# Decoder layer: diagonal self-attention, cross-attention and gated feed-forward over batches

A Trainium2 kernel in raw Bass, and a series of changes to it. Each change is traced through the code, then its result is given.

The preamble loads the weights, folds each head's query and key weights into one matrix (`qk_self`, `qk_cross`) with matmuls through `ps_s`, and folds the value bias into `bo_all`. For each batch, `self_part` weights the values by the diagonal of a causal softmax, `cross_part` attends to a context split into high and low parts, and a gated feed-forward block follows. The first `self_part` stands outside the loop; inside `Fori(1, B)` the previous batch's output projection and feed-forward are interleaved with the next batch's `self_part`. The tensor engine writes PSUM banks `ps_s`, `ps_t`, `ps_o` and `ps_m`, and the scalar and vector engines read them; `vals` first stages weights and later holds the value rows. Explicit semaphores such as `fold_mm`, `fold_cp` and `logit_mm`, with thresholds computed from group, batch or head, order the engines.

## The inputs

The reference program's inputs, by name, type and shape:

~~~text
x: float32 [4, 256, 128]
ctx_1024: float32 [4, 1601, 128]
L0_attn_P_q: float32 [16, 128, 64]
L0_attn_P_k: float32 [16, 128, 64]
L0_attn_P_v: float32 [16, 128, 64]
L0_attn_P_o: float32 [16, 128, 64]
L0_xattn_Wq: float32 [128, 1024]
L0_xattn_bq: float32 [1024]
L0_xattn_Wk: float32 [128, 1024]
L0_xattn_bk: float32 [1024]
L0_xattn_Wv: float32 [128, 1024]
L0_xattn_bv: float32 [1024]
L0_xattn_Wo: float32 [1024, 128]
L0_xattn_bo: float32 [128]
L0_xattn_ln_gamma: float32 [128]
L0_xattn_ln_beta: float32 [128]
L0_ffn_w_gate: int32 [384, 128]
L0_ffn_w_up: int32 [384, 128]
L0_ffn_w_down: int32 [128, 384]
~~~

## The kernel

This version passes the check below. Parts that the changes do not touch are left out, as marked.

~~~python
from contextlib import ExitStack
import concourse.bass as bass
from concourse import mybir
ALU = mybir.AluOpType
ACT = mybir.ActivationFunctionType
AX = mybir.AxisListType
F32 = mybir.dt.float32
F32R = mybir.dt.float32r
BF16 = mybir.dt.bfloat16
I32 = mybir.dt.int32
EPS = 1e-5
MASKED = -1e30
def decoder_layer(nc, x, ctx_t, pq_t, pk_t, pv, po, wq_t, wk_t, wq, wk, bq, bk, wv, bv, wo, bo, gamma, beta,
                  w_gate_t, w_up_t, w_down_t, out):
    B, SQ, D = x.shape
    SK = ctx_t.shape[2]
    DK, H = pq_t.shape[0], pq_t.shape[1]
    HV = wv.shape[1]
    P = 128
    QT = SQ // P
    NP = H // 2
    NC = HV // P
    KT = -(-SK // P)
    KL = SK - (KT - 1) * P
    CH = 4
    CW = SK // CH
    CL = SK - (CH - 1) * CW
    SKP = SK + SK % 2
    HID = w_gate_t.shape[1]
    HT = HID // P
    TEMP = 1.0 / float(DK) ** 0.5
    SHARP = float(DK) ** 0.5
    NU = H * QT
    NJ = NP * QT
    TG = -(-KT // 4)
    N_REST = 10
    NV = KT * 2
    with ExitStack() as ctx:
        def sb(name, shape, dt=F32):
            return ctx.enter_context(nc.sbuf_tensor(name, shape, dt))
        def pb(name, shape):
            return ctx.enter_context(nc.psum_tensor(name, shape, F32))
        def sem(name):
            return ctx.enter_context(nc.semaphore(name))
        w_pv = sb("w_pv", [P, HV])
        w_po = sb("w_po", [P, NC, D])
        w_wo = sb("w_wo", [P, NC, D])
        wv_hi = sb("wv_hi", [P, HV], F32R)
        wv_lo = sb("wv_lo", [P, HV], F32R)
        qk_self = sb("qk_self", [P, H, D])
        qk_cross = sb("qk_cross", [P, H, D])
        qbias = sb("qbias", [P, H])
        ub = sb("ub", [P, H])
        t0 = sb("t0", [P, H])
        bv_c = sb("bv_c", [P, NC])
        bo_in = sb("bo_in", [P, D])
        bo_all = sb("bo_all", [P, D])
        gamma_all = sb("gamma_all", [P, D])
        beta_all = sb("beta_all", [P, D])
# ... lines 60 to 88 left out
        wdiag = sb("wdiag", [P, QT, H])
        o_self_t = sb("o_self_t", [P, NC, P])
        tterm = sb("tterm", [P, QT, H])
        tterm8 = sb("tterm8", [P, QT, H])
# ... lines 93 to 97 left out
        ebias = sb("ebias", [P, 2])
        probs = sb("probs", [P, 2, SK])
        sums = sb("sums", [P, 8, 3])
        sum1 = sb("sum1", [P, 2])
        rsum = sb("rsum", [P, 2])
        rwide = sb("rwide", [P, 2, DK])
        o_self = probs[:, :, 0:HV]
        probs_t = sb("probs_t", [P, 2, 2, KT, P])
        wide_wq, wide_wk, wide_bq, wide_bk = (
            probs_t[:, :, :, :, :].rearrange("p j a i q -> p (j a i q)")[:, i * HV:(i + 1) * HV] for i in range(4))
        rt = sb("rt", [P, P])
        attn_t = sb("attn_t", [P, NP, SQ])
        y = sb("y", [P, QT, D])
        h_e = sb("h_e", [P, HT, SQ])
        h_act = sb("h_act", [P, HT, SQ])
        fin = sb("fin", [P, QT, D])
        stage = vals[:, :, :].rearrange("p k v -> p (k v)")
        st_pq, st_pk, st_wq, st_wk = (
            stage[0:DK, i * H * D:(i + 1) * H * D].rearrange("p (h d) -> p h d", h=H) for i in range(4))
        w_wv = stage[:, 4 * H * D:4 * H * D + HV]
        ints = stage[:, 4 * H * D + HV:4 * H * D + HV + 3 * HID].bitcast(I32)
        gate_int, up_int = ints[:, 0:HID], ints[:, HID:2 * HID]
        down_int = ints[:, 2 * HID:3 * HID].rearrange("p (c d) -> p c d", c=HT)
        bv_wide = stage[:, 4 * H * D + HV + 3 * HID:4 * H * D + 2 * HV + 3 * HID].rearrange("p (c n) -> p c n", c=NC)
        ps_s = pb("ps_s", [P, CH, 512])
        ps_t = [pb("ps_t0", [P, 512]), pb("ps_t1", [P, 512])]
        ps_o = pb("ps_o", [P, 512])
        ps_m = pb("ps_m", [P, 512])
        ps_h = [ps_o, ps_m]
        w_self = sem("w_self")
        w_cross = sem("w_cross")
        w_bias = sem("w_bias")
        bias_mul = sem("bias_mul")
        w_in = sem("w_in")
        x_got = sem("x_got")
        ctx_got = sem("ctx_got")
        out_put = sem("out_put")
        consts = sem("consts")
        fold_mm = sem("fold_mm")
        bias_done = sem("bias_done")
        fold_cp = sem("fold_cp")
        prep = sem("prep")
        dve_step = sem("dve_step")
        wvhi_done = sem("wvhi_done")
        ctxhi_done = sem("ctxhi_done")
        ctxlo_done = sem("ctxlo_done")
# ... lines 144 to 186 left out
        PRE_STEPS = 3
        FIRST_STEPS, SELF_STEPS, CROSS_STEPS, TAIL_STEPS = 2, 20, 129, 22
        NX = 3
        AV_CUT = (KT + 1) // 2
        V_HEAD = [0, 0] + [1] * (H - 2)
        V_OUT = (2, 1, 2, 3)
        V_ROWS, V_SCORES = 1, 1
        LAST_HIDDEN = 11
        assert sum(V_HEAD) + sum(V_OUT) + V_ROWS + V_SCORES + 2 == NV
        def batches(eng, self_part, cross_part, tail):
            self_part(0, False)
            with eng.Fori(1, B) as b:
                cross_part(b - 1, b)
                self_part(b, True)
            cross_part(B - 1, None)
            tail(B - 1)
        def v_bank(k):
            return ps_s[:, 2 + k % 2, :] if k < NV - 2 else (ps_o, ps_m)[k - (NV - 2)][:, :]
        @block.sync
        def _(sp):
            def load(s, dst, src):
                sp.dma_start(dst, src).then_inc(s, 16)
            def load_x(b):
                sp.dma_start(x_in[:, :, :], x[b].rearrange("(t p) d -> p t d", p=P)).then_inc(x_got, 16)
            def load_ctx(b):
                sp.dma_start(ctx_raw[:, 0:SK], ctx_t[b]).then_inc(ctx_got, 16)
            load_x(0)
            load(w_self, st_pq, pq_t)
            load(w_self, st_pk, pk_t)
            load(w_cross, st_wq, wq_t)
            load(w_cross, st_wk, wk_t)
            load(w_cross, w_wv, wv)
            load_ctx(0)
            rest = [
                (w_pv[:, :], pv), (w_po[:, :, :], po.rearrange("(c p) d -> p c d", p=P)),
                (w_wo[:, :, :], wo.rearrange("(c p) d -> p c d", p=P)),
                (bv_c[:, :], bv), (bo_in[:, :], bo.partition_broadcast(P)),
                (gamma_all[:, :], gamma.partition_broadcast(P)), (beta_all[:, :], beta.partition_broadcast(P)),
                (gate_int, w_gate_t), (up_int, w_up_t), (down_int, w_down_t.rearrange("(c p) d -> p c d", p=P)),
            ]
            assert len(rest) == N_REST
            for dst, src in rest:
                load(w_in, dst, src)
            for dst, src in ((wide_wq, wq), (wide_wk, wk), (wide_bq, bq.partition_broadcast(P)),
                             (wide_bk, bk.partition_broadcast(P))):
                load(w_bias, dst, src)
            with sp.Fori(1, B) as b:
                sp.wait_ge(x1_done, b)
                load_x(b)
                sp.wait_ge(ctxlo_done, b)
                load_ctx(b)
        @block.gpsimd
        def _(pool):
            pool.memset(ident[:, :], 0.0).then_inc(consts, 1)
            pool.memset(mask_b[:, :], 0.0).then_inc(consts, 1)
            pool.memset(nhalf[:, :], -0.5)
            pool.memset(ctx_raw[:, SK:SKP], 0.0)
            pool.wait_ge(consts, 2)
            pool.affine_select(out=ident[:, :], in_=ident[:, :], compare_op=ALU.not_equal, fill=1.0, base=0,
                               pattern=[[-1, P]], channel_multiplier=1).then_inc(consts, 1)
            pool.affine_select(out=mask_b[:, :], in_=mask_b[:, :], compare_op=ALU.is_ge, fill=MASKED, base=0,
                               pattern=[[-1, P]], channel_multiplier=1).then_inc(consts, 1)
            pool.wait_ge(consts, 4)
            pool.tensor_copy(ident_b[:, :], ident[:, :]).then_inc(consts, 1)
            pool.wait_ge(var_done, 1)
            pool.tensor_tensor(rstd[:, :], var[:, :], nhalf[:, :], ALU.pow).then_inc(rstd_done, 1)
            pool.wait_ge(w_bias, 64)
            pool.tensor_tensor(wide_wk, wide_wk, wide_bq, ALU.mult).then_inc(bias_mul, 1)
            pool.tensor_tensor(wide_wq, wide_wq, wide_bk, ALU.mult).then_inc(bias_mul, 1)
            pool.wait_ge(bias_mul, 2)
            pool.tensor_tensor(wide_bq, wide_bq, wide_bk, ALU.mult).then_inc(bias_mul, 1)
            with pool.Fori(1, 4 * B) as k:
                pool.wait_ge(var_done, k + 1)
                pool.tensor_tensor(rstd[:, :], var[:, :], nhalf[:, :], ALU.pow).then_inc(rstd_done, 1)
        @block.tensor
        def _(pe):
            pe.wait_ge(consts, 5)
            for g in range(8):
                pe.wait_ge(w_self if g < 4 else w_cross, 32 if g < 4 else 48)
                wa, wb = (st_pq, st_pk) if g < 4 else (st_wq, st_wk)
                for j in range(4):
                    h = 4 * (g % 4) + j
                    if g >= 4 and j == 0:
                        pe.wait_ge(fold_cp, g - 3)
                    mm = pe.matmul(ps_s[:, g % 4, j * D:(j + 1) * D], wa[:, h, :], wb[:, h, :], start=True, stop=True)
                mm.then_inc(fold_mm, 1)
            pe.wait_ge(prep, 2)
            pe.wait_ge(w_in, 16 * N_REST)
            for c in range(NC):
                mm = pe.matmul(ps_m[:, 0:D], bv_wide[:, c, :], w_wo[:, c, :], start=(c == 0), stop=(c == NC - 1))
            mm.then_inc(fold_mm, 1)
            pe.wait_ge(fold_cp, 9)
            pe.wait_ge(wvhi_done, 1)
            def transpose_rows(k, b):
                pe.wait_ge(xn_done[k], b + 1)
                for t in range(QT):
                    mm = pe.transpose(ps_m[:, t * P:(t + 1) * P], xn[k][:, t, :], ident[:, :])
                mm.then_inc(xt_mm[k], 1)
            def project_out(b):
                pe.wait_ge(attn_done, b * NJ + NJ)
                for t in range(QT):
                    for c in range(NP):
                        mm = pe.matmul(ps_o[:, t * P:(t + 1) * P], attn_t[:, c, t * P:(t + 1) * P], w_wo[:, c, :],
                                       start=(c == 0), stop=(c == NP - 1))
                mm.then_inc(y_mm, 1)
            def gate_up(b, c):
                bank = ps_h[c % 2]
                if c == 0:
                    pe.wait_ge(xt_cp[2], b + 1)
                if c >= 2:
                    pe.wait_ge(hact_done, b * HT + (c - 1))
                pe.matmul(bank[:, 0:SQ], gate_w[:, c * P:(c + 1) * P], xt[2][:, :], start=True, stop=True)
                pe.matmul(bank[:, SQ:2 * SQ], up_w[:, c * P:(c + 1) * P], xt[2][:, :], start=True,
                          stop=True).then_inc(ffn_mm, 1)
            def down(b):
                pe.wait_ge(hact_done, b * HT + HT)
                for t in range(QT):
                    for c in range(HT):
                        mm = pe.matmul(ps_o[:, t * P:(t + 1) * P], h_act[:, c, t * P:(t + 1) * P], down_w[:, c, :],
                                       start=(c == 0), stop=(c == HT - 1))
                mm.then_inc(down_mm, 1)
            def tail(b):
                project_out(b)
                transpose_rows(2, b)
                for c in range(HT):
                    gate_up(b, c)
                down(b)
            def values(b, first, n):
                for k in range(first, first + n):
                    i, half = k // 2, k % 2
                    rows = P if i < KT - 1 else KL
                    keys, cols = slice(i * P, i * P + rows), slice(half * 512, half * 512 + 512)
                    if k == 0:
                        pe.wait_ge(ctxhi_done, b + 1)
# ... lines 321 to 325 left out
                    if k == NV - 1:
                        pe.wait_ge(qlo_done, b * NP + 1)
                    dst = v_bank(k)[0:rows, :]
                    pe.matmul(dst, ctx_hi[:, keys], wv_hi[:, cols], start=True, stop=False)
                    pe.matmul(dst, ctx_hi[:, keys], wv_lo[:, cols], start=False, stop=False)
                    pe.matmul(dst, ctx_lo[:, keys], wv_hi[:, cols], start=False, stop=True).then_inc(v_mm, 1)
            def self_q(b, p, follows):
                if p >= 2:
                    pe.wait_ge(qs_cp, b * NP + (p - 1))
                elif follows:
                    pe.wait_ge(pt_act if p == 0 else pt_dve, b * NU * 2)
                for a in range(2):
                    mm = pe.matmul(ps_t[p % 2][:, a * SQ:(a + 1) * SQ], qk_self[:, 2 * p + a, :], xt[0][:, :],
                                   start=True, stop=True)
                mm.then_inc(qs_mm, 1)
            def self_part(b, follows):
                if not follows:
                    transpose_rows(0, b)
                    pe.wait_ge(xt_cp[0], b + 1)
                    self_q(b, 0, follows)
                for h in range(H):
                    if h % 2 == 0 and h // 2 + 1 < NP:
                        self_q(b, h // 2 + 1, follows)
                    values(b, sum(V_HEAD[:h]), V_HEAD[h])
                    pe.wait_ge(qs_cp, b * NP + (h // 2 + 1))
                    if h >= 2:
                        pe.wait_ge(es_done, b * H + (h - 1))
                    q = qs[:, (h // 2) % 2, (h % 2) * SQ:(h % 2 + 1) * SQ]
                    bank = ps_s[:, h % 2, :]
                    pe.matmul(bank[:, 0:P], q[:, 0:P], xt[0][:, 0:P], start=True, stop=False)
                    pe.matmul(bank[:, 0:P], ident_b[:, :], mask_b[:, :], start=False, stop=True)
                    pe.matmul(bank[:, P:P + SQ], q[:, P:SQ], xt[0][:, :], start=True, stop=False)
                    pe.matmul(bank[:, 2 * P:3 * P], ident_b[:, :], mask_b[:, :], start=False,
                              stop=True).then_inc(logit_mm, 1)
                    if follows and h == 1:
                        project_out(b - 1)
                    if follows and h == 5:
                        transpose_rows(2, b - 1)
                    if follows and h == 6:
                        gate_up(b - 1, 0)
                        gate_up(b - 1, 1)
                    if follows and h == LAST_HIDDEN:
                        gate_up(b - 1, 2)
                def self_values(t):
                    if t == 0:
                        pe.wait_ge(qs_cp, b * NP + NP)
                    else:
                        pe.wait_ge(os_done, b * QT + t)
                    for n in range(2):
                        mm = pe.matmul(ps_t[n][:, :], xt[0][:, t * P:(t + 1) * P], w_pv[:, n * 512:(n + 1) * 512],
                                       start=True, stop=True)
                    mm.then_inc(vs_mm, 1)
                def turn_self(t):
                    pe.wait_ge(os_done, b * QT + (t + 1))
                    if t == 0:
                        pe.wait_ge(es_done, b * H + H)
                    for c in range(NC):
                        mm = pe.transpose(ps_s[:, c // 4, (c % 4) * P:(c % 4 + 1) * P],
                                          o_self[:, t, c * P:(c + 1) * P], ident[:, :])
                    mm.then_inc(ot_mm, 1)
                def project_self(t):
                    pe.wait_ge(ot_cp, b * QT + (t + 1))
                    if t == 0 and follows:
                        pe.wait_ge(fin_done, b)
                    for c in range(NC):
                        mm = pe.matmul(ps_o[:, t * P:(t + 1) * P], o_self_t[:, c, :], w_po[:, c, :],
                                       start=(c == 0), stop=(c == NC - 1))
                    mm.then_inc(ys_mm, 1)
                self_values(0)
                values(b, sum(V_HEAD) + sum(V_OUT[:0]), V_OUT[0])
                if follows:
                    down(b - 1)
                turn_self(0)
                self_values(1)
                values(b, sum(V_HEAD) + sum(V_OUT[:1]), V_OUT[1])
                project_self(0)
                turn_self(1)
                values(b, sum(V_HEAD) + sum(V_OUT[:2]), V_OUT[2])
                project_self(1)
                values(b, sum(V_HEAD) + sum(V_OUT[:3]), V_OUT[3])
            def cross_part(b, nxt):
                transpose_rows(1, b)
# ... lines 408 to 410 left out
                for t in range(QT):
                    mm = pe.matmul(ps_o[:, t * H:(t + 1) * H], xt[1][:, t * P:(t + 1) * P], ub[:, :],
                                   start=True, stop=True)
                mm.then_inc(t_mm, 1)
                def cross_q(p):
                    for a in range(2):
                        mm = pe.matmul(ps_m[:, a * SQ:(a + 1) * SQ], qk_cross[:, 2 * p + a, :], xt[1][:, :],
                                       start=True, stop=True)
                    mm.then_inc(q_mm, 1)
                def scores(u):
                    p, t, a = u // 4, u // 2 % 2, u % 2
                    at = a * SQ + t * P
                    hi, lo = q_hi[:, p % 2, at:at + P], q_lo[:, p % 2, at:at + P]
                    pe.wait_ge(qhi_done, b * NP + (p + 1))
                    pe.wait_ge(qlo_done, b * NP + (p + 1))
                    if u == 0:
                        pe.wait_ge(v_cp, b * NV + NV - 2)
                    for c in range(CH):
                        if u > 0 and c != 1:
                            pe.wait_ge(exp_done, b * NU * NX + (NX * (u - 1) + max(c, 1)))
                        n = CW if c < CH - 1 else SKP - (CH - 1) * CW
                        keys, dst = slice(c * CW, c * CW + n), ps_s[:, c, 0:n]
                        pe.matmul(dst, hi, ctx_hi[:, keys], start=True, stop=False)
                        pe.matmul(dst, hi, ctx_lo[:, keys], start=False, stop=False)
                        pe.matmul(dst, lo, ctx_hi[:, keys], start=False, stop=True).then_inc(s_mm, 1)
                def transposes(u, groups):
                    for g in groups:
                        if g < NX:
                            pe.wait_ge(exp_done, b * NU * NX + (NX * u + g + 1))
                        if u > 0 or g >= 2:
                            pe.wait_ge(pt_act if g % 2 == 0 else pt_dve, b * NU * 2 + (2 * u + g // 2))
                        for i in range(4 * g, min(4 * g + 4, KT)):
                            n = P if i < KT - 1 else KL
                            mm = pe.transpose(ps_t[g % 2][0:n, (i % 4) * P:(i % 4 + 1) * P],
                                              probs[:, u % 2, i * P:i * P + n], ident[:, :])
                        mm.then_inc(pt_mm, 1)
                def weigh(j, part):
                    p = j // QT
# ... lines 449 to 465 left out
                    if part == 1:
                        mm.then_inc(av_mm, 1)
                def turn_weights(j):
                    pe.wait_ge(rwide_done, b * NJ + (j + 1))
                    if j > 0:
                        pe.wait_ge(rt_cp, b * NJ + j)
                    pe.wait_ge(qlo_done, b * NP + min((2 * j + 2) // 4 + 1, NP))
                    pe.transpose(ps_m[:, 0:P], rwide[:, :, :].rearrange("p a k -> p (a k)"),
                                 ident[:, :]).then_inc(rt_mm, 1)
# ... lines 475 to 507 left out
        def _(act):
            act.wait_ge(w_cross, 48)
            act.activation(wv_hi[:, :], w_wv, ACT.Copy).then_inc(wvhi_done, 1)
            def copy_rows(k, b):
                act.wait_ge(xt_mm[k], b + 1)
                act.activation(xt[k][:, :], ps_m[:, 0:SQ], ACT.Copy).then_inc(xt_cp[k], 1)
            def gate_exp(b, c):
                act.wait_ge(ffn_mm, b * HT + (c + 1))
                act.activation(h_e[:, c, :], ps_h[c % 2][:, 0:SQ], ACT.Exp, scale=-1.0).then_inc(sig_done, 1)
            def store(b):
                act.wait_ge(fin_done, b + 1)
                act.dma_start(out[b].rearrange("(t p) d -> p t d", p=P), fin[:, :, :]).then_inc(out_put, 16)
            def tail(b):
                copy_rows(2, b)
                for c in range(HT):
                    gate_exp(b, c)
                store(b)
                act.wait_ge(out_put, 16 * (b + 1))
            def values(b, first, n):
                for k in range(first, first + n):
                    rows = P if k // 2 < KT - 1 else KL
                    act.wait_ge(v_mm, b * NV + (k + 1))
                    act.activation(vals[0:rows, k // 2, (k % 2) * 512:(k % 2 + 1) * 512],
                                   v_bank(k)[0:rows, :], ACT.Copy).then_inc(v_cp, 1)
            def self_q(b, p):
                act.wait_ge(qs_mm, b * NP + (p + 1))
                if p >= 2:
                    act.wait_ge(logit_mm, b * H + 2 * (p - 1))
                act.activation(qs[:, p % 2, :], ps_t[p % 2][:, :], ACT.Copy).then_inc(qs_cp, 1)
            def split_ctx(b, follows):
                act.wait_ge(ctx_got, b * 16 + 16)
                if follows:
                    act.wait_ge(s_mm, b * NU * CH)
                act.activation(ctx_hi[:, :], ctx_raw[:, :], ACT.Copy).then_inc(ctxhi_done, 1)
            def self_part(b, follows):
                if not follows:
                    act.wait_ge(consts, 5)
                    split_ctx(b, follows)
                    copy_rows(0, b)
                    self_q(b, 0)
                for h in range(H):
                    if h % 2 == 0 and h // 2 + 1 < NP:
                        self_q(b, h // 2 + 1)
                    values(b, sum(V_HEAD[:h]), V_HEAD[h])
                    act.wait_ge(nmax_done, b * H + (h + 1))
                    if h >= 2:
                        act.wait_ge(diag_done, b * H + (h - 1))
                    for t in range(QT):
                        lo, n = t * P, (t + 1) * P
                        ins = act.activation(es[:, h % 2, lo:lo + n], ps_s[:, h % 2, lo:lo + n], ACT.Exp,
                                             bias=nmx8[:, h, t:t + 1], scale=SHARP, accum_out=sums_s[:, t, h:h + 1])
                    ins.then_inc(es_done, 1)
                    if follows and h == 5:
                        copy_rows(2, b - 1)
                    if follows and h == 6:
                        gate_exp(b - 1, 0)
                        gate_exp(b - 1, 1)
                    if follows and h == LAST_HIDDEN:
                        gate_exp(b - 1, 2)
                def copy_self(t):
                    act.wait_ge(ot_mm, b * QT + (t + 1))
                    if t > 0:
                        act.wait_ge(ys_mm, b * QT + t)
                    act.activation(o_self_t[:, :, :], ps_s[:, 0:2, :].rearrange("p b (c n) -> p (b c) n", n=P),
                                   ACT.Copy).then_inc(ot_cp, 1)
                values(b, sum(V_HEAD) + sum(V_OUT[:0]), V_OUT[0])
                copy_self(0)
                values(b, sum(V_HEAD) + sum(V_OUT[:1]), V_OUT[1])
                copy_self(1)
                values(b, sum(V_HEAD) + sum(V_OUT[:2]), V_OUT[2])
                if follows:
                    store(b - 1)
                values(b, sum(V_HEAD) + sum(V_OUT[:3]), V_OUT[3])
                if follows:
                    act.wait_ge(out_put, b * 16)
            def cross_part(b, nxt):
                copy_rows(1, b)
                values(b, NV - 2 - V_SCORES - V_ROWS, V_ROWS)
                def cross_q_hi(p):
                    act.wait_ge(q_mm, b * NP + (p + 1))
                    for a in range(2):
                        ins = act.activation(q_hi[:, p % 2, a * SQ:(a + 1) * SQ], ps_m[:, a * SQ:(a + 1) * SQ],
                                             ACT.Identity, bias=qbias[:, 2 * p + a:2 * p + a + 1])
                    ins.then_inc(qhi_done, 1)
# ... lines 592 to 601 left out
                def copy_group(u, g):
                    j, a = u // 2, u % 2
                    act.wait_ge(pt_mm, b * NU * TG + (TG * u + g + 1))
                    if g == 0 and j >= 2:
                        act.wait_ge(av_mm, b * NJ + (j - 1))
                    n = min(4, KT - 4 * g)
                    act.activation(probs_t[:, j % 2, a, 4 * g:4 * g + n, :],
                                   ps_t[0][:, 0:n * P].rearrange("p (i q) -> p i q", q=P),
                                   ACT.Copy).then_inc(pt_act, 1)
                def copy_weights(j):
                    act.wait_ge(rt_mm, b * NJ + (j + 1))
                    if j > 0:
                        act.wait_ge(attn_done, b * NJ + j)
                    act.activation(rt[:, :], ps_m[:, 0:P], ACT.Copy).then_inc(rt_cp, 1)
                cross_q_hi(0)
                values(b, NV - 2 - V_SCORES, V_SCORES)
                values(b, NV - 2, 2)
                exps(0)
                for u in range(NU):
# ... lines 621 to 623 left out
                    copy_group(u, 2)
                    if u % 2 == 0 and u > 0:
                        copy_weights(u // 2 - 1)
                    if u % 4 == 1 and u // 4 + 1 < NP:
                        cross_q_hi(u // 4 + 1)
                if nxt is not None:
                    copy_rows(0, nxt)
                    split_ctx(nxt, True)
                    self_q(nxt, 0)
                copy_weights(NJ - 1)
            batches(act, self_part, cross_part, tail)
        @block.vector
        def _(dve):
            steps, base = [0], [0]
            def then(ins):
                steps[0] += 1
                ins.then_inc(dve_step, 1)
                dve.wait_ge(dve_step, base[0] + steps[0])
            def moments(src):
                for t in range(QT):
                    ins = dve.bn_stats(stats[:, t, :], src[:, t, :])
                then(ins)
                dve.memset(spare[:, :], 0.0)
                for t in range(QT):
                    ins = dve.bn_aggr(mv[:, t, :], stats[:, t, :])
                then(ins)
                dve.tensor_scalar(var[:, :], mv[:, :, 1], EPS, None, ALU.add).then_inc(var_done, 1)
            def scaled(k, src, dst):
                dve.wait_ge(rstd_done, k + 1)
                for t in range(QT):
                    ins = dve.tensor_scalar(dst[:, t, :], src[:, t, :], mv[:, t, 0:1], rstd[:, t:t + 1],
                                            ALU.subtract, ALU.mult)
                return ins
            def normalise(k, src, dst):
                moments(src)
                return scaled(k, src, dst)
            dve.wait_ge(x_got, 16)
            normalise(0, x_in, xn[0]).then_inc(xn_done[0], 1)
            for g in range(4):
                dve.wait_ge(fold_mm, g + 1)
                dve.tensor_copy(qk_self[:, 4 * g:4 * g + 4, :],
                                ps_s[:, g, :].rearrange("p (h d) -> p h d", h=4)).then_inc(fold_cp, 1)
            dve.wait_ge(wvhi_done, 1)
            dve.tensor_tensor(wv_lo[:, :], w_wv, wv_hi[:, :].bitcast(F32), ALU.subtract).then_inc(prep, 1)
            for g in range(4):
                dve.wait_ge(fold_mm, g + 5)
                dve.tensor_copy(qk_cross[:, 4 * g:4 * g + 4, :],
                                ps_s[:, g, :].rearrange("p (h d) -> p h d", h=4)).then_inc(fold_cp, 1)
            dve.wait_ge(w_in, 16 * N_REST)
            dve.tensor_copy(bv_wide, bv_c[:, :].unsqueeze(2).broadcast_to([P, NC, P])).then_inc(prep, 1)
            dve.tensor_scalar(gate_w[:, :], gate_int, 1.0 / 127.0, None, ALU.mult)
            dve.tensor_scalar(up_w[:, :], up_int, 1.0 / 127.0, None, ALU.mult)
            then(dve.tensor_scalar(down_w[:, :, :], down_int, 1.0 / 127.0, None, ALU.mult))
            dve.wait_ge(fold_mm, 9)
            dve.tensor_tensor(bo_all[:, :], ps_m[:, 0:D], bo_in[:, :], ALU.add).then_inc(fold_cp, 1)
            assert steps[0] == PRE_STEPS
            steps[0], base[0] = 0, PRE_STEPS
            def both(row):
                return row[:, :].unsqueeze(1).broadcast_to([P, QT, D])
            def tail_rows(b, k, parts=(0, 1, 2)):
                if 0 in parts:
                    dve.wait_ge(y_mm, b + 1)
                    then(dve.tensor_tensor(y[:, :, :], ps_o[:, 0:SQ].rearrange("p (t d) -> p t d", d=D), both(bo_all),
                                           ALU.add))
                    then(dve.tensor_tensor(y[:, :, :], y[:, :, :], xn[1][:, :, :], ALU.add))
                    moments(y)
                if 1 in parts:
                    then(scaled(k, y, y))
                    then(dve.tensor_tensor(y[:, :, :], y[:, :, :], both(gamma_all), ALU.mult))
                    then(dve.tensor_tensor(y[:, :, :], y[:, :, :], both(beta_all), ALU.add))
                    then(dve.tensor_tensor(x2[:, :, :], x1[:, :, :], y[:, :, :], ALU.add))
                    moments(x2)
                if 2 in parts:
                    scaled(k + 1, x2, xn[2]).then_inc(xn_done[2], 1)
            def tail_hidden(b, c, parts=(0, 1, 2)):
                if 0 in parts:
                    dve.wait_ge(sig_done, b * HT + (c + 1))
                    then(dve.tensor_scalar(h_e[:, c, :], h_e[:, c, :], 1.0, None, ALU.add))
                    then(dve.reciprocal(h_e[:, c, 0:P], h_e[:, c, 0:P]))
                if 1 in parts:
# ... lines 704 to 709 left out
            def tail_out(b):
                dve.wait_ge(down_mm, b + 1)
                dve.tensor_tensor(fin[:, :, :], ps_o[:, 0:SQ].rearrange("p (t d) -> p t d", d=D), x2[:, :, :],
                                  ALU.add).then_inc(fin_done, 1)
            def tail(b):
                tail_rows(b, 4 * b + 2)
                for c in range(HT):
                    tail_hidden(b, c)
                dve.wait_ge(out_put, b * 16)
                tail_out(b)
            def ctx_rest(b):
                dve.wait_ge(ctxhi_done, b + 1)
                dve.tensor_tensor(ctx_lo[:, :], ctx_raw[:, :], ctx_hi[:, :].bitcast(F32),
                                  ALU.subtract).then_inc(ctxlo_done, 1)
            def self_part(b, follows):
                if not follows:
                    ctx_rest(b)
                def diagonal(h):
                    dve.wait_ge(es_done, b * H + (h + 1))
                    for t in range(QT):
                        ins = dve.scalar_tensor_tensor(out=junk[:, h % 2, t, :],
                                                       in0=es[:, h % 2, 2 * t * P:(2 * t + 1) * P],
                                                       scalar=1.0, in1=ident[:, :], op0=ALU.mult, op1=ALU.mult,
                                                       accum_out=diag_s[:, t, h:h + 1])
                    ins.then_inc(diag_done, 1)
                for h in range(H):
                    if follows and 2 <= h < 5:
                        tail_rows(b - 1, 4 * b - 1, (h - 2,))
                    dve.wait_ge(logit_mm, b * H + (h + 1))
                    for t in range(QT):
                        lo, n = t * P, (t + 1) * P
                        ins = dve.tensor_reduce(nmx[:, h, t:t + 1], ps_s[:, h % 2, lo:lo + n], AX.X, ALU.max,
                                                negate=True)
                    then(ins)
                    dve.tensor_scalar(nmx8[:, h, :], nmx[:, h, :], SHARP, None, ALU.mult).then_inc(nmax_done, 1)
                    if h > 0:
                        diagonal(h - 1)
                    if follows and 7 <= h < 7 + 3 * HT:
                        tail_hidden(b - 1, (h - 7) // 3, ((h - 7) % 3,))
                diagonal(H - 1)
                then(dve.reciprocal(rsum_s[:, :, :], sums_s[:, :, :]))
                dve.wait_ge(diag_done, b * H + H)
                then(dve.tensor_tensor(wdiag[:, :, :], diag_s[:, :, :], rsum_s[:, :, :], ALU.mult))
                for t in range(QT):
                    dve.wait_ge(vs_mm, b * QT + (t + 1))
                    for n in range(2):
                        w = wdiag[:, t, 8 * n:8 * n + 8].unsqueeze(2).broadcast_to([P, 8, DK])
                        ins = dve.tensor_tensor(o_self[:, t, n * 512:(n + 1) * 512].rearrange("p (h k) -> p h k", k=DK),
                                                ps_t[n][:, :].rearrange("p (h k) -> p h k", k=DK), w, ALU.mult)
                    ins.then_inc(os_done, 1)
                    if follows and t == 0:
                        tail_out(b - 1)
                    if not follows and t == 0:
                        for k, (dst, src) in enumerate(((qbias, wide_wk), (ub, wide_wq), (t0, wide_bq))):
                            dve.wait_ge(bias_mul, k + 1)
                            ins = dve.tensor_reduce(dst[:, :], src.rearrange("p (h k) -> p h k", k=DK), AX.X, ALU.add)
                        ins.then_inc(bias_done, 1)
                dve.wait_ge(ys_mm, b * QT + QT)
                ins = dve.tensor_tensor(x1[:, :, :], ps_o[:, 0:SQ].rearrange("p (t d) -> p t d", d=D), x_in[:, :, :],
                                        ALU.add)
                ins.then_inc(x1_done, 1)
                dve.wait_ge(x1_done, b + 1)
                normalise(4 * b + 1, x1, xn[1]).then_inc(xn_done[1], 1)
                assert steps[0] == (SELF_STEPS if not follows else CROSS_STEPS + FIRST_STEPS + TAIL_STEPS + SELF_STEPS)
            def cross_part(b, nxt):
# ... lines 775 to 782 left out
                def cross_q_lo(p):
                    dve.wait_ge(qhi_done, b * NP + (p + 1))
                    for a in range(2):
                        cols = slice(a * SQ, (a + 1) * SQ)
                        ins = dve.scalar_tensor_tensor(out=q_lo[:, p % 2, cols], in0=ps_m[:, cols],
                                                       scalar=qbias[:, 2 * p + a:2 * p + a + 1],
                                                       in1=q_hi[:, p % 2, cols].bitcast(F32),
                                                       op0=ALU.add, op1=ALU.subtract)
                    ins.then_inc(qlo_done, 1)
                def maxima(u):
# ... lines 793 to 804 left out
                    dve.scalar_tensor_tensor(out=ebias[:, u % 2:u % 2 + 1], in0=nb[:, :], scalar=-TEMP,
                                             in1=tterm8[:, t, h:h + 1], op0=ALU.mult,
                                             op1=ALU.add).then_inc(ebias_done, 1)
                def copy_group(u, g):
                    j, a = u // 2, u % 2
# ... lines 810 to 814 left out
                    dve.tensor_copy(probs_t[0:rows, j % 2, a, 4 * g:4 * g + n, :],
                                    ps_t[1][0:rows, 0:n * P].rearrange("p (i q) -> p i q", q=P)).then_inc(pt_dve, 1)
                def weights_wide(j):
                    s0 = 2 * (j % 4)
                    dve.wait_ge(exp_done, b * NU * NX + NX * (2 * j + 2))
                    then(dve.tensor_reduce(sum1[:, :], sums[:, s0:s0 + 2, :], AX.X, ALU.add))
                    then(dve.reciprocal(rsum[:, :], sum1[:, :]))
                    if j > 0:
                        dve.wait_ge(rt_mm, b * NJ + j)
                    dve.tensor_copy(rwide[:, :, :], rsum[:, :].unsqueeze(2).broadcast_to([P, 2, DK])).then_inc(rwide_done, 1)
                def normal_out(j):
                    p, t = j // QT, j % QT
                    dve.wait_ge(rt_cp, b * NJ + (j + 1))
                    dve.wait_ge(av_mm, b * NJ + (j + 1))
                    dve.tensor_tensor(attn_t[:, p, t * P:(t + 1) * P], ps_o[:, 0:P], rt[:, :],
                                      ALU.mult).then_inc(attn_done, 1)
                cross_q_lo(0)
                maxima(0)
                for u in range(NU):
                    if u % 2 == 0 and u >= 4:
                        normal_out(u // 2 - 2)
                    if u + 1 < NU:
# ... lines 837 to 841 left out
                    if u % 2 == 1:
                        weights_wide(u // 2)
                    if u % 4 == 1 and u // 4 + 1 < NP:
                        cross_q_lo(u // 4 + 1)
                    if nxt is not None and u == NU - 4:
                        dve.wait_ge(x_got, nxt * 16 + 16)
                        moments(x_in)
                    if nxt is not None and u == NU - 3:
                        scaled(4 * nxt - 2, x_in, xn[0]).then_inc(xn_done[0], 1)
                if nxt is not None:
                    ctx_rest(nxt)
                normal_out(NJ - 1)
                assert steps[0] == CROSS_STEPS + (FIRST_STEPS if nxt is not None else 0)
            batches(dve, self_part, cross_part, tail)
def kernel(**inputs):
    import numpy as np
    import concourse.bacc as bacc
    from concourse.bass_utils import run_bass_kernel_spmd
    a = {k: np.asarray(v) for k, v in inputs.items()}
    def heads_last(w):
        return w.transpose(2, 0, 1)
    def by_head(w):
        return w.reshape(w.shape[0], -1, 64).transpose(2, 1, 0)
    laid = {
        "x": a["x"],
        "ctx_t": a["ctx_1024"].transpose(0, 2, 1),
        "pq_t": heads_last(a["L0_attn_P_q"]),
        "pk_t": heads_last(a["L0_attn_P_k"]),
        "pv": a["L0_attn_P_v"].transpose(1, 0, 2).reshape(128, -1),
        "po": a["L0_attn_P_o"].transpose(0, 2, 1).reshape(-1, 128),
        "wq_t": by_head(a["L0_xattn_Wq"]),
        "wk_t": by_head(a["L0_xattn_Wk"]),
        "wq": a["L0_xattn_Wq"],
        "wk": a["L0_xattn_Wk"],
        "bq": a["L0_xattn_bq"],
        "bk": a["L0_xattn_bk"],
        "wv": a["L0_xattn_Wv"],
        "bv": a["L0_xattn_bv"].reshape(-1, 128).T,
        "wo": a["L0_xattn_Wo"],
        "bo": a["L0_xattn_bo"],
        "gamma": a["L0_xattn_ln_gamma"],
        "beta": a["L0_xattn_ln_beta"],
        "w_gate_t": a["L0_ffn_w_gate"].T,
        "w_up_t": a["L0_ffn_w_up"].T,
        "w_down_t": a["L0_ffn_w_down"].T,
    }
    nc = bacc.Bacc("TRN2", target_bir_lowering=False, num_devices=1)
    arrays, args = {}, []
    for name, v in laid.items():
        v = np.ascontiguousarray(v)
        arrays[f"in_{name}"] = v
        args.append(nc.dram_tensor(f"in_{name}", v.shape, mybir.dt.from_np(v.dtype), kind="ExternalInput").ap())
    out = nc.dram_tensor("out_x", a["x"].shape, F32, kind="ExternalOutput").ap()
    decoder_layer(nc, *args, out)
    r = run_bass_kernel_spmd(nc, [arrays], core_ids=[0])
    return r.results[0]["out_x"]
~~~

## The check

Each version is built for the chip and then run in the instruction-level simulator with its race detector on. The run must end, and the outputs must be finite and agree with the reference within bounds. A version can fail by a data race (a PSUM bank conflict among them), a semaphore race, a deadlock, NaN or inf, wrong values, a read of memory that it has not written, or a refusal by the build. The simulator fills memory that was never written with NaN and refuses most reads of bytes that still belong to an earlier tile.

## Change 1, to the kernel above

~~~diff
--- before.py
+++ after.py
@@ -14,7 +14,7 @@
                   w_gate_t, w_up_t, w_down_t, out):
     B, SQ, D = x.shape
     SK = ctx_t.shape[2]
-    DK, H = pq_t.shape[0], pq_t.shape[1]
+    DK, H = pq_t.shape[0] // 2, pq_t.shape[1] * 2
     HV = wv.shape[1]
     P = 128
     QT = SQ // P
@@ -113,7 +113,7 @@
         fin = sb("fin", [P, QT, D])
         stage = vals[:, :, :].rearrange("p k v -> p (k v)")
         st_pq, st_pk, st_wq, st_wk = (
-            stage[0:DK, i * H * D:(i + 1) * H * D].rearrange("p (h d) -> p h d", h=H) for i in range(4))
+            stage[:, i * NP * D:(i + 1) * NP * D].rearrange("p (h d) -> p h d", h=NP) for i in range(4))
         w_wv = stage[:, 4 * H * D:4 * H * D + HV]
         ints = stage[:, 4 * H * D + HV:4 * H * D + HV + 3 * HID].bitcast(I32)
         gate_int, up_int = ints[:, 0:HID], ints[:, HID:2 * HID]
@@ -261,21 +261,23 @@
         @block.tensor
         def _(pe):
             pe.wait_ge(consts, 5)
-            for g in range(8):
-                pe.wait_ge(w_self if g < 4 else w_cross, 32 if g < 4 else 48)
-                wa, wb = (st_pq, st_pk) if g < 4 else (st_wq, st_wk)
+            for g in range(4):
+                pe.wait_ge(w_self if g < 2 else w_cross, 32 if g < 2 else 48)
+                wa, wb = (st_pq, st_pk) if g < 2 else (st_wq, st_wk)
+                if g >= 2:
+                    pe.wait_ge(fold_cp, g - 1)
                 for j in range(4):
-                    h = 4 * (g % 4) + j
-                    if g >= 4 and j == 0:
-                        pe.wait_ge(fold_cp, g - 3)
-                    mm = pe.matmul(ps_s[:, g % 4, j * D:(j + 1) * D], wa[:, h, :], wb[:, h, :], start=True, stop=True)
+                    for a in range(2):
+                        rows, p = slice(a * DK, (a + 1) * DK), 4 * (g % 2) + j
+                        mm = pe.matmul(ps_s[:, 2 * (g % 2) + a, j * D:(j + 1) * D], wa[rows, p, :], wb[rows, p, :],
+                                       start=True, stop=True)
                 mm.then_inc(fold_mm, 1)
             pe.wait_ge(prep, 2)
             pe.wait_ge(w_in, 16 * N_REST)
             for c in range(NC):
                 mm = pe.matmul(ps_m[:, 0:D], bv_wide[:, c, :], w_wo[:, c, :], start=(c == 0), stop=(c == NC - 1))
             mm.then_inc(fold_mm, 1)
-            pe.wait_ge(fold_cp, 9)
+            pe.wait_ge(fold_cp, 5)
             pe.wait_ge(wvhi_done, 1)
             def transpose_rows(k, b):
                 pe.wait_ge(xn_done[k], b + 1)
@@ -659,22 +661,22 @@
                 return scaled(k, src, dst)
             dve.wait_ge(x_got, 16)
             normalise(0, x_in, xn[0]).then_inc(xn_done[0], 1)
-            for g in range(4):
-                dve.wait_ge(fold_mm, g + 1)
-                dve.tensor_copy(qk_self[:, 4 * g:4 * g + 4, :],
-                                ps_s[:, g, :].rearrange("p (h d) -> p h d", h=4)).then_inc(fold_cp, 1)
-            dve.wait_ge(wvhi_done, 1)
-            dve.tensor_tensor(wv_lo[:, :], w_wv, wv_hi[:, :].bitcast(F32), ALU.subtract).then_inc(prep, 1)
-            for g in range(4):
-                dve.wait_ge(fold_mm, g + 5)
-                dve.tensor_copy(qk_cross[:, 4 * g:4 * g + 4, :],
-                                ps_s[:, g, :].rearrange("p (h d) -> p h d", h=4)).then_inc(fold_cp, 1)
+            folded = 0
+            for weights in (qk_self, qk_cross):
+                if weights is qk_cross:
+                    dve.wait_ge(wvhi_done, 1)
+                    dve.tensor_tensor(wv_lo[:, :], w_wv, wv_hi[:, :].bitcast(F32), ALU.subtract).then_inc(prep, 1)
+                for g in range(2):
+                    folded += 1
+                    dve.wait_ge(fold_mm, folded)
+                    dve.tensor_copy(weights[:, 8 * g:8 * g + 8, :].rearrange("p (j a) d -> p a j d", a=2),
+                                    ps_s[:, 2 * g:2 * g + 2, :].rearrange("p a (j d) -> p a j d", d=D)).then_inc(fold_cp, 1)
             dve.wait_ge(w_in, 16 * N_REST)
             dve.tensor_copy(bv_wide, bv_c[:, :].unsqueeze(2).broadcast_to([P, NC, P])).then_inc(prep, 1)
             dve.tensor_scalar(gate_w[:, :], gate_int, 1.0 / 127.0, None, ALU.mult)
             dve.tensor_scalar(up_w[:, :], up_int, 1.0 / 127.0, None, ALU.mult)
             then(dve.tensor_scalar(down_w[:, :, :], down_int, 1.0 / 127.0, None, ALU.mult))
-            dve.wait_ge(fold_mm, 9)
+            dve.wait_ge(fold_mm, 5)
             dve.tensor_tensor(bo_all[:, :], ps_m[:, 0:D], bo_in[:, :], ALU.add).then_inc(fold_cp, 1)
             assert steps[0] == PRE_STEPS
             steps[0], base[0] = 0, PRE_STEPS
@@ -858,19 +860,20 @@
     import concourse.bacc as bacc
     from concourse.bass_utils import run_bass_kernel_spmd
     a = {k: np.asarray(v) for k, v in inputs.items()}
-    def heads_last(w):
-        return w.transpose(2, 0, 1)
+    def pairs(w):
+        h, k, d = w.shape
+        return w.reshape(h // 2, 2, k, d).transpose(1, 2, 0, 3).reshape(2 * k, h // 2, d)
     def by_head(w):
-        return w.reshape(w.shape[0], -1, 64).transpose(2, 1, 0)
+        return w.reshape(w.shape[0], -1, 64).transpose(1, 2, 0)
     laid = {
         "x": a["x"],
         "ctx_t": a["ctx_1024"].transpose(0, 2, 1),
-        "pq_t": heads_last(a["L0_attn_P_q"]),
-        "pk_t": heads_last(a["L0_attn_P_k"]),
+        "pq_t": pairs(a["L0_attn_P_q"].transpose(0, 2, 1)),
+        "pk_t": pairs(a["L0_attn_P_k"].transpose(0, 2, 1)),
         "pv": a["L0_attn_P_v"].transpose(1, 0, 2).reshape(128, -1),
         "po": a["L0_attn_P_o"].transpose(0, 2, 1).reshape(-1, 128),
-        "wq_t": by_head(a["L0_xattn_Wq"]),
-        "wk_t": by_head(a["L0_xattn_Wk"]),
+        "wq_t": pairs(by_head(a["L0_xattn_Wq"])),
+        "wk_t": pairs(by_head(a["L0_xattn_Wk"])),
         "wq": a["L0_xattn_Wq"],
         "wk": a["L0_xattn_Wk"],
         "bq": a["L0_xattn_bq"],
~~~

The folding weights are packed two heads to the 128 partitions, and the fold runs in four groups of eight matmuls with fewer semaphore counts. Two things are to be checked: whether the `ps_s` banks and rearranged copies put each head at its own index of `qk_self` and `qk_cross`, and whether all `fold_mm` and `fold_cp` thresholds match the new increments and protect `ps_s` from early reuse.

`pairs` stores dimension k of head 2p + a in row 64a + k of pair p. For group g the tensor engine contracts rows 64a to 64a + 63 of pair p = 4 * (g % 2) + j into bank 2 * (g % 2) + a, columns 128j to 128j + 127. Four j fill the 512 columns, and the two row halves never share a bank. The copy reads bank 2g + a, block j, and writes index 8g + 2j + a. With p = 4g + j that index is 2p + a, the right head.

`fold_mm` rises once per group, on its last matmul, and once after the bias matmuls: 5 in all. The vector engine waits for `folded` = 1 to 4 and then for 5. `fold_cp` rises four times for copies and once for `bo_all`, which meets `pe.wait_ge(fold_cp, 5)`.

Group 2 reuses banks 0 and 1 after `fold_cp` 1, the copy that read them. Group 3 reuses banks 2 and 3 after `fold_cp` 2. The wait for 5 covers both `qk_cross` copies before the logits write `ps_s`. Each threshold matches its producer.

Verdict: it passes the check.

Result: the version passed the check.

## Change 2, on top of change 1

~~~diff
--- before.py
+++ after.py
@@ -272,13 +272,14 @@
                         mm = pe.matmul(ps_s[:, 2 * (g % 2) + a, j * D:(j + 1) * D], wa[rows, p, :], wb[rows, p, :],
                                        start=True, stop=True)
                 mm.then_inc(fold_mm, 1)
-            pe.wait_ge(prep, 2)
-            pe.wait_ge(w_in, 16 * N_REST)
-            for c in range(NC):
-                mm = pe.matmul(ps_m[:, 0:D], bv_wide[:, c, :], w_wo[:, c, :], start=(c == 0), stop=(c == NC - 1))
-            mm.then_inc(fold_mm, 1)
-            pe.wait_ge(fold_cp, 5)
-            pe.wait_ge(wvhi_done, 1)
+            def fold_bias():
+                pe.wait_ge(prep, 2)
+                pe.wait_ge(w_in, 16 * N_REST)
+                for c in range(NC):
+                    mm = pe.matmul(ps_o[:, 0:D], bv_wide[:, c, :], w_wo[:, c, :], start=(c == 0), stop=(c == NC - 1))
+                mm.then_inc(fold_mm, 1)
+                pe.wait_ge(fold_cp, 4)
+                pe.wait_ge(wvhi_done, 1)
             def transpose_rows(k, b):
                 pe.wait_ge(xn_done[k], b + 1)
                 for t in range(QT):
@@ -343,8 +344,10 @@
             def self_part(b, follows):
                 if not follows:
                     transpose_rows(0, b)
+                    pe.wait_ge(fold_cp, 2)
                     pe.wait_ge(xt_cp[0], b + 1)
                     self_q(b, 0, follows)
+                    fold_bias()
                 for h in range(H):
                     if h % 2 == 0 and h // 2 + 1 < NP:
                         self_q(b, h // 2 + 1, follows)
@@ -677,7 +680,7 @@
             dve.tensor_scalar(up_w[:, :], up_int, 1.0 / 127.0, None, ALU.mult)
             then(dve.tensor_scalar(down_w[:, :, :], down_int, 1.0 / 127.0, None, ALU.mult))
             dve.wait_ge(fold_mm, 5)
-            dve.tensor_tensor(bo_all[:, :], ps_m[:, 0:D], bo_in[:, :], ALU.add).then_inc(fold_cp, 1)
+            dve.tensor_tensor(bo_all[:, :], ps_o[:, 0:D], bo_in[:, :], ALU.add).then_inc(fold_cp, 1)
             assert steps[0] == PRE_STEPS
             steps[0], base[0] = 0, PRE_STEPS
             def both(row):
~~~

The bias fold moves into `fold_bias`, called after the first `self_q`, writes `ps_o` instead of `ps_m`, and waits for `fold_cp` at 4. Two things are to be checked: whether the vector engine's read of `ps_o` into `bo_all` is ordered before `project_self(0)` writes `ps_o`, and whether all reads of the weights staged in `vals` finish before the scalar engine's `values` overwrites them.

`fold_bias` writes `ps_o` and raises `fold_mm` to 5; the vector engine waits for 5 and reads `ps_o` into `bo_all`. `project_self(0)` waits for `ot_cp` at 1, which `copy_self(0)` raises after `ot_mm`, which `turn_self(0)` raises after `os_done` at 1. The vector engine raises `os_done` many instructions after the `bo_all` step. The Trainium skill (PSUM — Partial Sum Buffer) calls the vector engine's queue strict FIFO, and between that step and `os_done` the vector engine waits many times, through `then`, for later instructions of its own to complete, so the read of `ps_o` is over. Nothing else uses `ps_o` between: value pieces below 24 go to `ps_s`.

The staged weights are read by the fold matmuls, by the copy into `wv_hi`, and by the vector engine for `wv_lo`, `gate_w`, `up_w` and `down_w`; `fold_bias` reads `bv_wide`. `V_HEAD` is 0 for heads 0 and 1, so the scalar engine first writes `vals` at head 2, having waited for `nmax_done` at 2. Those increments follow the vector engine's preamble, including its wait for `fold_mm` at 5, which covers the fold and bias matmuls. The scalar engine's own read into `wv_hi` raised `wvhi_done`, which the vector engine also awaited. Every reader is done.

Verdict: it passes the check.

Result: the version passed the check.

## Change 3, on top of change 2

~~~diff
--- before.py
+++ after.py
@@ -390,8 +390,11 @@
                     mm.then_inc(ot_mm, 1)
                 def project_self(t):
                     pe.wait_ge(ot_cp, b * QT + (t + 1))
-                    if t == 0 and follows:
-                        pe.wait_ge(fin_done, b)
+                    if t == 0:
+                        if follows:
+                            pe.wait_ge(fin_done, b)
+                        else:
+                            pe.wait_ge(fold_cp, 5)
                     for c in range(NC):
                         mm = pe.matmul(ps_o[:, t * P:(t + 1) * P], o_self_t[:, c, :], w_po[:, c, :],
                                        start=(c == 0), stop=(c == NC - 1))
@@ -679,8 +682,8 @@
             dve.tensor_scalar(gate_w[:, :], gate_int, 1.0 / 127.0, None, ALU.mult)
             dve.tensor_scalar(up_w[:, :], up_int, 1.0 / 127.0, None, ALU.mult)
             then(dve.tensor_scalar(down_w[:, :, :], down_int, 1.0 / 127.0, None, ALU.mult))
-            dve.wait_ge(fold_mm, 5)
-            dve.tensor_tensor(bo_all[:, :], ps_o[:, 0:D], bo_in[:, :], ALU.add).then_inc(fold_cp, 1)
+            dve.wait_ge(fold_mm, 9)
+            dve.tensor_tensor(bo_all[:, :], ps_m[:, 0:D], bo_in[:, :], ALU.add).then_inc(fold_cp, 1)
             assert steps[0] == PRE_STEPS
             steps[0], base[0] = 0, PRE_STEPS
             def both(row):
~~~

The first `project_self(0)` gains a wait for `fold_cp` at 5, and the vector engine's `bo_all` step now waits for `fold_mm` at 9 and reads `ps_m`. Two things are to be checked: whether the tensor engine's increments of `fold_mm` reach 9, and whether `ps_m` holds the result of `fold_bias` when `bo_all` is computed.

In the version it starts from, the tensor engine raises `fold_mm` after each of four groups and once at the end of `fold_bias`, which runs only under `if not follows`, so once. That makes 5, and no other printed line raises it. The vector engine now stops at `dve.wait_ge(fold_mm, 9)` for good.

Behind that line stand the fifth increment of `fold_cp`, `ctx_rest(0)` with `ctxlo_done`, and the first `nmax_done`. The scalar engine stops at `act.wait_ge(nmax_done, b * H + (h + 1))` for 1, before any `es_done`. `fold_bias` passes, as four copies brought `fold_cp` to 4, but the logits of head 2 wait for `es_done` at 1. The tensor engine cannot get past head 2, and it holds no further `fold_mm` increment anyway. The new wait in `project_self(0)` is never reached.

The bank is a second fault. `fold_bias` writes `ps_o[:, 0:D]`, while `ps_m` holds the transposes of `xn[0]`, so `bo_all` would be wrong. The wait precedes that read, so the deadlock comes first.

Verdict: it deadlocks.

Result: the version deadlocked.

~~~text
DeadlockException: Deadlock detected!
simulate(): machine quiescent with 32 timeline(s) still parked — deadlock:
  core 0 I-122: parked on SemWait { wait: SyncWait { sync_type: semaphore, id: 119, ant_name: Some("var_done"), wait_mode: sem_ge_reg, wait_value: None, wait_reg: Some("Pool_tmp_119") }, receive_overhead_ns: 35 }
  core 0 I-123: parked on DeviceAcquire { device: Engine { engine: Pool, component: WAIT_STAGE }, role: OTHER, parts: DeviceParts { mask: 65535, mode: 0 } }
  core 0 I-202: parked on DeviceAcquire { device: Engine { engine: PE, component: WAIT_STAGE }, role: OTHER, parts: DeviceParts { mask: 65535, mode: 0 } }
  core 0 I-202: parked on SemWait { wait: SyncWait { sync_type: semaphore, id: 116, ant_name: Some("ctxlo_done"), wait_mode: sem_ge_imm, wait_value: Some(1), wait_reg: None }, receive_overhead_ns: 29 }
[cut]
~~~

## Change 4, on top of change 2

~~~diff
--- before.py
+++ after.py
@@ -390,8 +390,11 @@
                     mm.then_inc(ot_mm, 1)
                 def project_self(t):
                     pe.wait_ge(ot_cp, b * QT + (t + 1))
-                    if t == 0 and follows:
-                        pe.wait_ge(fin_done, b)
+                    if t == 0:
+                        if follows:
+                            pe.wait_ge(fin_done, b)
+                        else:
+                            pe.wait_ge(fold_cp, 5)
                     for c in range(NC):
                         mm = pe.matmul(ps_o[:, t * P:(t + 1) * P], o_self_t[:, c, :], w_po[:, c, :],
                                        start=(c == 0), stop=(c == NC - 1))
~~~

In the first batch's `project_self(0)`, the tensor engine now waits for `fold_cp` to reach 5 before writing `ps_o`, which `fold_bias` also uses. Two things are to be checked: whether the fifth increment of `fold_cp` comes without depending on tensor work behind this wait, and whether the read of `ps_o` into `bo_all` is complete before `project_self(0)` overwrites that bank.

In the version it starts from, `fold_cp` rises twice for `qk_self`, twice for `qk_cross`, and a fifth time with the `tensor_tensor` into `bo_all`. That step waits for `fold_mm` at 5, which is four groups plus the last matmul of `fold_bias`. `fold_bias` runs right after the first `self_q`, well before `project_self(0)`, and its own wait asks `fold_cp` only for 4, which the copies supply. The vector engine's other needs in its preamble, `x_got`, `w_in`, `wvhi_done` and `rstd_done`, come from loads, from the scalar engine's first activation and from the pool engine. The fifth increment needs no tensor work behind the new wait.

The increment is attached to the instruction that reads `ps_o[:, 0:D]`, and by the Trainium skill (PSUM — Partial Sum Buffer) such an update fires on completion. After `pe.wait_ge(fold_cp, 5)` the read is over, and only then do the matmuls of `project_self(0)` write the bank. Between `fold_bias` and that point nothing else uses `ps_o`: value pieces 0 to 21 use `ps_s`, and `project_out`, `gate_up` and `down` are under `if follows`. Later batches take the `fin_done` branch.

Verdict: it passes the check.

Result: the version passed the check.
